# Batch 0's attention scores stay in the PSUM banks of G and U instead of being copied to ROWS[0]; batch 1's scores move to SIM and TR, and the semaphore counts are renumbered to match

A Trainium2 kernel in raw Bass, reviewed for correctness before it was run.

## The reference

~~~python
import numpy as np
import jax
import jax.numpy as jnp
def _softmax(x, axis=-1):
    return jax.nn.softmax(x, axis=axis)
def _gelu(x):
    return jax.nn.gelu(x, approximate=True)
def _silu(x):
    return jax.nn.silu(x)
def _sigmoid(x):
    return jax.nn.sigmoid(x)
def _layernorm(x, axis=-1, eps=1e-05):
    m = jnp.mean(x, axis=axis, keepdims=True)
    v = jnp.var(x, axis=axis, keepdims=True)
    return (x - m) / jnp.sqrt(v + eps)
def _scatter_add(tgt, idx, src, axis=0):
    return tgt.at[idx].add(src)
def _segment_sum(src, seg, n):
    return jax.ops.segment_sum(src, seg, n)
kernel_name = 'mk_xattn_ffn_d1_seqx_r4_c53b2c'
def setup_inputs(seed: int=0):
    np.random.seed(seed)
    _w = jnp.asarray
    def _rec_inputs():
        import jax
        import jax.numpy as jnp
        _rk = jax.random.key(seed)
        x = 0.5 + 0.2887 * jax.random.normal(jax.random.fold_in(_rk, 1), (4, 512, 512), jnp.float32)
        _lenS = 512 - jax.random.randint(jax.random.fold_in(_rk, 7), (4,), 0, max(1, 512 // 4) + 1, jnp.int32)
        _lenS2 = 512 - jax.random.randint(jax.random.fold_in(_rk, 8), (4,), 0, max(1, 512 // 4) + 1, jnp.int32)
        _ctx_512P = jax.random.normal(jax.random.fold_in(_rk, 11), (4, 16, 128), jnp.float32)
        _ctx_512c = jax.random.dirichlet(jax.random.fold_in(_rk, 511), 0.3 * jnp.ones((16,), jnp.float32), (4, 512))
        _ctx_512t = jnp.einsum('bsk,bkd->bsd', _ctx_512c, _ctx_512P)
        _ctx_512t = _ctx_512t * jax.lax.rsqrt(jnp.mean(jnp.square(_ctx_512t)) + 1e-12) * 0.953939
        ctx_512 = -0.000392918 + 0.999932 * (_ctx_512t + 0.3 * jax.random.normal(jax.random.fold_in(_rk, 611), (4, 512, 128), jnp.float32))
        return (x, ctx_512)
    x, ctx_512 = _rec_inputs()
    def _L0_xattn_setup():
        import jax, jax.numpy as jnp
        import numpy as np
        B, N, D = (16, 512, 128)
        H = 4
        TOP_K_RATIO = 0.3
        key = jax.random.key(seed)
        k1, k2, k3, k4 = jax.random.split(key, 4)
        h = jax.random.normal(k1, (B, N, D), dtype=jnp.float32)
        adj_raw = jax.random.uniform(k2, (B, N, N), dtype=jnp.float32)
        lim = 1.0 / np.sqrt(D)
        Wq = jax.random.uniform(k3, (D, D), minval=-lim, maxval=lim, dtype=jnp.float32)
        Wk = jax.random.uniform(k4, (D, D), minval=-lim, maxval=lim, dtype=jnp.float32)
        gamma_raw = jnp.float32(-0.85)
        return {'h': h, 'adj_raw': adj_raw, 'Wq': Wq, 'Wk': Wk, 'gamma_raw': gamma_raw}
    _L0_xattn_all = _L0_xattn_setup()
    _L0_xattn_in = {k: v for k, v in _L0_xattn_all.items() if k in ('Wq', 'Wk', 'gamma_raw')}
    del _L0_xattn_all
    def _L0_ffn_setup():
        import jax, jax.numpy as jnp
        import numpy as np
        EPS = 1e-05
        RMS_EPS = 1e-06
        def _rmsnorm(x):
            return x * jax.lax.rsqrt(jnp.mean(x * x, axis=-1, keepdims=True) + RMS_EPS)
        def _act_quant(x):
            scale = 127.0 / jnp.clip(jnp.max(jnp.abs(x), axis=-1, keepdims=True), EPS)
            q = jnp.round(jnp.clip(x * scale, -128.0, 127.0)) / scale
            return x + jax.lax.stop_gradient(q - x)
        def _weight_quant(w):
            scale = 1.0 / jnp.clip(jnp.mean(jnp.abs(w)), EPS)
            q = jnp.round(jnp.clip(w * scale, -1.0, 1.0)) / scale
            return w + jax.lax.stop_gradient(q - w)
        def _bitlinear(x, w):
            xq = _act_quant(_rmsnorm(x))
            wq = _weight_quant(w)
            return jnp.einsum('bsi,oi->bso', xq, wq)
        key = jax.random.key(seed)
        k1, k2, k3, k4 = jax.random.split(key, 4)
        B, S, D, F = (2, 512, 512, 2048)
        x = jax.random.normal(k1, (B, S, D), dtype=jnp.float32)
        w_gate = jax.random.normal(k2, (F, D), dtype=jnp.float32) * 0.02
        w_up = jax.random.normal(k3, (F, D), dtype=jnp.float32) * 0.02
        w_down = jax.random.normal(k4, (D, F), dtype=jnp.float32) * 0.02
        return {'x': x, 'w_gate': w_gate, 'w_up': w_up, 'w_down': w_down}
    _L0_ffn_all = _L0_ffn_setup()
    _L0_ffn_in = {k: v for k, v in _L0_ffn_all.items() if k in ('w_gate', 'w_up', 'w_down')}
    del _L0_ffn_all
    return {'x': x, 'ctx_512': ctx_512, 'L0_xattn_Wq': _L0_xattn_in['Wq'], 'L0_xattn_Wk': _L0_xattn_in['Wk'], 'L0_xattn_gamma_raw': _L0_xattn_in['gamma_raw'], 'L0_ffn_w_gate': _L0_ffn_in['w_gate'], 'L0_ffn_w_up': _L0_ffn_in['w_up'], 'L0_ffn_w_down': _L0_ffn_in['w_down']}
def reference(x, ctx_512, L0_xattn_Wq, L0_xattn_Wk, L0_xattn_gamma_raw, L0_ffn_w_gate, L0_ffn_w_up, L0_ffn_w_down):
    import jax
    import jax.numpy as jnp
    def _L0_xattn_ref(h, adj_raw, Wq, Wk, gamma_raw):
        import jax, jax.numpy as jnp
        import numpy as np
        B, N, D = (16, 512, 128)
        H = 4
        TOP_K_RATIO = 0.3
        b, n, dm = h.shape
        d = dm // H
        Q = (h @ Wq.T).reshape(b, n, H, d).transpose(0, 2, 1, 3)
        K = (h @ Wk.T).reshape(b, n, H, d).transpose(0, 2, 1, 3)
        sim = jnp.einsum('bhnd,bhmd->bnm', Q, K) / (jnp.sqrt(jnp.float32(d)) * H)
        k = max(1, int(n * TOP_K_RATIO))
        topk_vals = jax.lax.top_k(sim, k)[0]
        threshold = topk_vals[:, :, -1:]
        sparse_mask = (sim >= threshold).astype(sim.dtype)
        A_learned = jax.nn.sigmoid(sim) * sparse_mask
        A_learned = (A_learned + jnp.swapaxes(A_learned, -1, -2)) * 0.5
        gamma = jax.nn.sigmoid(gamma_raw)
        return (1.0 - gamma) * adj_raw + gamma * A_learned
    def _L0_ffn_ref(x, w_gate, w_up, w_down):
        import jax, jax.numpy as jnp
        import numpy as np
        EPS = 1e-05
        RMS_EPS = 1e-06
        def _rmsnorm(x):
            return x * jax.lax.rsqrt(jnp.mean(x * x, axis=-1, keepdims=True) + RMS_EPS)
        def _act_quant(x):
            scale = 127.0 / jnp.clip(jnp.max(jnp.abs(x), axis=-1, keepdims=True), EPS)
            q = jnp.round(jnp.clip(x * scale, -128.0, 127.0)) / scale
            return x + jax.lax.stop_gradient(q - x)
        def _weight_quant(w):
            scale = 1.0 / jnp.clip(jnp.mean(jnp.abs(w)), EPS)
            q = jnp.round(jnp.clip(w * scale, -1.0, 1.0)) / scale
            return w + jax.lax.stop_gradient(q - w)
        def _bitlinear(x, w):
            xq = _act_quant(_rmsnorm(x))
            wq = _weight_quant(w)
            return jnp.einsum('bsi,oi->bso', xq, wq)
        gate = jax.nn.silu(_bitlinear(x, w_gate))
        up = _bitlinear(x, w_up)
        return _bitlinear(gate * up, w_down)
    x = x + _L0_xattn_ref(ctx_512, _layernorm(x, axis=-1), L0_xattn_Wq, L0_xattn_Wk, L0_xattn_gamma_raw)
    x = x + _L0_ffn_ref(_layernorm(x, axis=-1), L0_ffn_w_gate, L0_ffn_w_up, L0_ffn_w_down)
    return x
_drawn_inputs = setup_inputs
def setup_inputs(seed=0):
    import zlib
    import numpy as np
    out = dict(_drawn_inputs(seed))
    spreads = {}
    factors = {}
    for name, (base, spread) in spreads.items():
        noise = np.random.default_rng([zlib.crc32(name.encode()), seed]).standard_normal(out[name].shape)
        drawn = base * np.exp(spread * noise) if base else spread * noise
        out[name] = jnp.asarray(drawn.astype(out[name].dtype))
    for name, factor in factors.items():
        out[name] = (out[name] * factor).astype(out[name].dtype)
    return out
~~~

## The kernel before

This version passed the check below.

Parts that the change does not touch are left out, as marked.

~~~python
from contextlib import ExitStack
import concourse.bass as bass
from concourse import mybir
P = 128
F32 = mybir.dt.float32
F16 = mybir.dt.float16
I32 = mybir.dt.int32
I16 = mybir.dt.int16
I8 = mybir.dt.int8
U8 = mybir.dt.uint8
ALU = mybir.AluOpType
ACT = mybir.ActivationFunctionType
AX = mybir.AxisListType
BIG = 3.0e38
UNIT = 2.0 ** -24
HEADS, TOP_K_RATIO = 4, 0.3
LN_EPS, RMS_EPS, Q_EPS = 1e-5, 1e-6, 1e-5
def build(nc, x, ctx_h, Wq, Wk, gamma_raw, w_gate, w_up, w_down, out):
    B, N, D = x.shape
    DM = ctx_h.shape[2]
    F = w_gate.shape[0]
    NT = N // P
    KD = D // P
    KF = F // P
    HF = F // 2
    TILES = B * NT
    GROUP = 2048
    K_TOP = max(1, int(N * TOP_K_RATIO))
    SIM_SCALE = 1.0 / (float(DM // HEADS) ** 0.5 * HEADS)
    AIM = K_TOP - 4.5
    START_Z = 0.525
    STEPS = (1 / 170, 1 / 250, 1 / 250, 1 / 500)
    ROUNDS = 4
    ACT_LAST = (1, 2, 3)
    BISECTIONS = 300
    WARM = 6
    assert NT == 4 and DM == P and F == 2048 and N == D == 512
    with ExitStack() as stack:
        def sb(name, shape, dt=F32):
            return stack.enter_context(nc.sbuf_tensor(name, shape, dt))
        def ps(name, shape, dt=F32):
            return stack.enter_context(nc.psum_tensor(name, shape, dt))
        def sem(name):
            return stack.enter_context(nc.semaphore(name))
        X = sb("X", [P, B, NT, D])
        C = sb("C", [P, B, NT, DM])
# ... lines 47 to 52 left out
        M = sb("M", [P, DM])
# ... lines 54 to 61 left out
        STAGE = [S0, S1, S0]
        QUANT = [WdT[:, :, :].rearrange("p k d -> p (k d)").rearrange("p (g s f) -> p g s f", g=4, s=2)]
# ... lines 64 to 77 left out
        GT = sb("GT", [P, N])
        ROWS = [sb(f"rows{k}", [P, NT, N]) for k in range(2)]
        SIG = sb("sig", [P, NT, N])
        mask = sb("mask", [P, N])
        qx = sb("qx", [P, NT, D], F16)
        xqT = sb("xqT", [P, NT, KD, P], F16)
        bnx = sb("bnx", [P, NT, 6])
        mvx = sb("mvx", [P, NT, 2])
        bns = sb("bns", [P, NT, 6])
        mvs = sb("mvs", [P, NT, 2])
        lnc = sb("lnc", [P, 4, NT])
        srch = sb("srch", [P, 8, NT])
        sd, nthr, thr_t, cs, c_fin, off, thr, ptmp = (srch[:, k, :] for k in range(8))
        m8 = sb("m8", [P, NT, 8])
        pick = sb("pick", [P, NT, 8])
# ... lines 93 to 109 left out
        G = ps("G", [P, HF])
        U = ps("U", [P, HF])
        DN = ps("DN", [P, 512])
        AT = ps("AT", [P, 512])
        SIM = ps("SIM", [P, 512])
        TR = ps("TR", [P, 512])
        def at_bank(a, j):
            return (TR, AT, SIM, TR if a else DN)[j]
        place_t = place[:, :].unsqueeze(1).to_broadcast([P, NT, 8])
        def rounds_to(a):
            return ROUNDS * a + sum(k < a for k in ACT_LAST)
        def down_bank(i):
            return (DN, AT, SIM, TR)[i % NT] if i >= TILES - NT else DN
        def last_bank(c):
            return (TR[:, 0:D // 2], G[:, 0:D // 2])[c]
        def sim_bank(a, j):
            if a == 0:
                return (SIM[:, :], TR[:, :], U[:, 0:512], U[:, 512:1024])[j]
            if a == 1:
                return (G[:, 0:512], G[:, 512:1024], U[:, 0:512], U[:, 512:1024])[j]
            return SIM[:, :]
        s_small = sem("s_small")
        s_gamin = sem("s_gamin")
        s_ctx = sem("s_ctx")
        s_ctx2 = [sem(f"s_ctx2_{k}") for k in range(2)]
        s_xin = [sem(f"s_xin{k}") for k in range(B)]
        s_win = [[sem(f"s_win{w}_{g}") for g in range(4)] for w in range(3)]
        s_const = sem("s_const")
        s_wabs_act = sem("s_wabs_act")
        s_wabs_dve = sem("s_wabs_dve")
        s_wtot = sem("s_wtot")
# ... lines 141 to 152 left out
        GT_ready = sem("GT_ready")
        sim_psum = sem("sim_psum")
        sim_ready = sem("sim_ready")
        tanh_ready = sem("tanh_ready")
        sig_ready = sem("sig_ready")
        xstat = sem("xstat")
# ... lines 159 to 165 left out
        flag_psum = sem("flag_psum")
        a_ready = sem("a_ready")
        w_ready = sem("w_ready")
        aT_psum = sem("aT_psum")
# ... lines 170 to 193 left out
        ABS_ACT = ((1,), (0, 1, 2, 3), (0, 1, 2, 3))
        n_act = [sum(len(ABS_ACT[v]) for v in range(w + 1)) for w in range(3)]
        n_dve = [4 * (w + 1) - n_act[w] for w in range(3)]
        W_ORDER = [(0, 1, 2, 3), (0, 1, 2, 3), (0, 1, 2, 3)]
# ... lines 198 to 201 left out
        def _(sp):
# ... lines 203 to 251 left out
            def store_last(c):
                sp.wait_ge(final_half, c + 1)
                f = slice(c * D // 2, (c + 1) * D // 2)
                sp.dma_start(out[B - 1, N - P:N, f], X[:, B - 1, NT - 1, f]).then_inc(s_out, 16)
            w_load(0, w_gate, 0); w_load(0, w_gate, 1); w_load(0, w_gate, 2); w_load(0, w_gate, 3)
# ... lines 257 to 269 left out
        def _(pe):
            def m_product():
                pe.wait_ge(s_small, 32)
                nc.tensor.matmul(DN[:, 0:DM], wqk[:, 0, :], wqk[:, 1, :], start=True, stop=True).then_inc(s_m, 1)
            def pre(a):
                if a == 0:
# ... lines 276 to 283 left out
            def pre_g(a):
                if a == 0:
                    pe.wait_ge(s_msb, 1)
                pe.wait_ge(hT_ready, a + 1)
                nc.tensor.matmul(AT[:, :], M[:, :], hT[:, :], start=True, stop=True).then_inc(gt_psum, 1)
            def sims(a, *js):
                for j in js:
                    if j == 0:
                        pe.wait_ge(GT_ready, a + 1)
                    if a == 1 and j >= 2:
                        pe.wait_ge(sim_ready, j + 1)
                    if a >= 2:
                        pe.wait_ge(sim_ready, NT * a + j)
                    if a >= 2 and j == 0:
                        pe.wait_ge(x1_ready, NT * (a - 1) - 1)
                    nc.tensor.matmul(sim_bank(a, j), GT[:, j * P:(j + 1) * P], hT[:, :],
                                     start=True, stop=True).then_inc(sim_psum, 1)
            def a_self(j):
                pe.wait_ge(a_ready, j + 1)
                if j == 1:
                    pe.wait_ge(GT_ready, 2)
                if j == 0:
                    pe.wait_ge(sim_ready, 2)
                if j == 2:
                    pe.wait_ge(sim_ready, 1)
                if j == 3:
                    pe.wait_ge(s_wscale, 2)
                nc.tensor.matmul(at_bank(0, j)[:, :], identf[:, :], SIG[:, j, :], start=True, stop=False)
            def a_transposed(j):
                pe.wait_ge(a_ready, NT)
                for s in range(NT):
                    last = nc.tensor.matmul(at_bank(0, j)[:, s * P:(s + 1) * P], SIG[:, s, j * P:(j + 1) * P],
                                            identf[:, :], start=False, stop=(s == NT - 1))
                last.then_inc(aT_psum, 1)
            def a_transposes(a, *js):
                pe.wait_ge(a_ready, NT * a + NT)
                for j in js:
                    if j == 1 and a + 1 < B:
                        pe.wait_ge(GT_ready, a + 2)
                    if j == 0:
                        pe.wait_ge(x1_ready, NT * a)
                    if j == 1:
                        pe.wait_ge(x1_ready, NT * a - 2)
                    if j == 2:
                        pe.wait_ge(sim_ready, NT * min(a + 2, B))
                    if j == 3:
                        pe.wait_ge(x1_ready, NT * a + 1)
                    for s in range(NT):
                        last = nc.tensor.transpose(at_bank(a, j)[:, s * P:(s + 1) * P], SIG[:, s, j * P:(j + 1) * P],
                                                   identf[:, :])
                    last.then_inc(aT_psum, 1)
            def miss_total(a):
                pe.wait_ge(miss_ready, a + 1)
                pe.wait_ge(GT_ready, min(a + 2, B))
                if a:
                    pe.wait_ge(x1_ready, NT * a - 2)
                nc.tensor.matmul(AT[:, 0:NT], onesf[:, :], miss[:, :], start=True, stop=True).then_inc(flag_psum, 1)
            def warm(n, w):
                pe.wait_ge(qx_ready, 1) if w else pe.wait_ge(xc_ready, 1)
                pe.wait_ge(sim_ready, 2 * NT)
                for k in range(n):
                    nc.tensor.matmul(U[:, 0:P], onesf[:, :], onesf[:, :], start=True, stop=True)
            def gate(u):
                i, hs = divmod(u, 2)
                b, t = divmod(i, NT)
                if hs == 0:
                    pe.wait_ge(xqT_ready[t], 16 * (b + 1))
                if i == 0:
                    pe.wait_ge(s_wt[0][2 * hs], 16)
                    pe.wait_ge(s_wt[0][2 * hs + 1], 16)
                pe.wait_ge(silu_done, u) if u else pe.wait_ge(sim_ready, NT + 2)
                for c in range(2):
                    n = 2 * hs + c
                    for k in range(KD):
                        last = nc.tensor.matmul(G[:, c * 512:(c + 1) * 512], xqT[:, t, k, :],
                                                WgT[:, 4 * n:4 * n + 4, k, :], start=(k == 0), stop=(k == KD - 1))
                last.then_inc(g_psum, 1)
            def up(u):
                i, hs = divmod(u, 2)
                t = i % NT
                pe.wait_ge(mul_done, u) if u else pe.wait_ge(sim_ready, 2 * NT)
                if i == 0:
                    pe.wait_ge(s_wt[1][2 * hs], 32)
                    pe.wait_ge(s_wt[1][2 * hs + 1], 32)
                for c in range(2):
                    n = 2 * hs + c
                    for k in range(KD):
                        last = nc.tensor.matmul(U[:, c * 512:(c + 1) * 512], xqT[:, t, k, :],
                                                WuT[:, 4 * n:4 * n + 4, k, :], start=(k == 0), stop=(k == KD - 1))
                    if u == 2 * TILES - 1 and c == 0:
                        last.then_inc(u_first, 1)
                last.then_inc(u_psum, 1)
            def down(i, hs):
                if hs == 0:
                    pe.wait_ge(hqT_ready[i % 2], 16 * (i // 2 + 1))
                if hs == 0:
# ... lines 380 to 383 left out
                    elif i <= TILES - NT:
                        pe.wait_ge(final_done, i)
                    else:
                        pe.wait_ge(x1_ready, NT * B)
                for k in range(hs * KF // 2, (hs + 1) * KF // 2):
# ... lines 389 to 392 left out
            def down_last(c):
                i = TILES - 1
                pe.wait_ge(silu_done, 2 * TILES) if c else pe.wait_ge(x1_ready, NT * B)
                for k in range(KF):
                    if c == 0 and k in (0, KF // 2):
# ... lines 398 to 402 left out
            def w_total(w):
# ... lines 404 to 407 left out
                if w == 2:
                    pe.wait_ge(x1_ready, NT)
                nc.tensor.matmul(DN[:, 0:4], onesf[:, :], wsum[:, w, :], start=True, stop=True).then_inc(s_wtot, 1)
            pe.wait_ge(s_const, 1)
            for k in range(WARM):
                nc.tensor.matmul(G[:, 0:P], onesf[:, :], onesf[:, :], start=True, stop=True)
            pe.wait_ge(s_const, 5)
            pre(0); m_product(); pre_g(0); sims(0, 0); sims(0, 1); sims(0, 2); sims(0, 3); w_total(0); pre(1); pre_g(1)
            sims(1, 0); sims(1, 1); sims(1, 2); sims(1, 3); w_total(1); miss_total(0); a_self(0)
            a_self(1); a_self(2); a_self(3); a_transposed(0); a_transposed(1); a_transposed(2); a_transposed(3); pre(2); pre_g(2); sims(2, 0); warm(8, 0)
            warm(8, 1); gate(0); up(0); miss_total(1); sims(2, 1); gate(1); w_total(2); sims(2, 2); sims(2, 3)
            a_transposes(1, 0); up(1); a_transposes(1, 1); gate(2); a_transposes(1, 2); a_transposes(1, 3); up(2)
            gate(3); up(3); pre(3); gate(4); up(4); gate(5); up(5); down(0, 0); gate(6); up(6); down(0, 1)
            gate(7); up(7); pre_g(3); gate(8); sims(3, 0); miss_total(2); sims(3, 1); up(8); sims(3, 2); gate(9)
            down(1, 0); down(1, 1); sims(3, 3); up(9); gate(10); up(10); gate(11); up(11); a_transposes(2, 0)
            a_transposes(2, 1); a_transposes(2, 2); down(2, 0); down(2, 1); gate(12); up(12); a_transposes(2, 3)
            gate(13); up(13); down(3, 0); down(3, 1); gate(14); up(14); down(4, 0); down(4, 1); gate(15); up(15)
# ... lines 425 to 432 left out
        def _(act):
            A = nc.scalar.activation
            def evac_hT(a):
                act.wait_ge(ctxT_psum, a + 1)
                if a:
                    act.wait_ge(sim_psum, NT * a)
                A(hT[:, :], AT[:, :], ACT.Copy).then_inc(hT_ready, 1)
            def evac_GT(a):
                act.wait_ge(gt_psum, a + 1)
                A(GT[:, :], AT[:, :], ACT.Copy).then_inc(GT_ready, 1)
            def sims(a, *js):
                for j in js:
                    act.wait_ge(sim_psum, NT * a + j + 1)
                    if a >= 2 and j == 0:
                        act.wait_ge(qx_ready, NT * (a - 1))
                    A(ROWS[a % 2][:, j, :], sim_bank(a, j), ACT.Copy).then_inc(sim_ready, 1)
            def tanhs(a, *js):
                for j in js:
                    act.wait_ge(sim_ready, NT * a + j + 1)
                    if a and j == 0:
                        act.wait_ge(aT_psum, NT * a)
                        if a > 1:
                            act.wait_ge(w_ready, NT * (a - 1))
                    A(SIG[:, j, :], ROWS[a % 2][:, j, :], ACT.Tanh, scale=0.5).then_inc(tanh_ready, 1)
            def counts(a, r, p):
                act.wait_ge(thr_act, 2 * (rounds_to(a) + r) + p + 1)
                if a and r == 0:
                    act.wait_ge(cnt_act, NT * rounds_to(a))
                    if a - 1 in ACT_LAST:
                        act.wait_ge(miss_ready, a)
                for j in (2 * p, 2 * p + 1):
                    A(junk_c[:, j, :].bitcast(U8) if r == ROUNDS else junk_c[:, j, :], ROWS[a % 2][:, j, :], ACT.Sign, bias=nthr[:, j:j + 1],
                      accum_out=cs[:, j:j + 1]).then_inc(cnt_act, 1)
            def centre(a, *js):
                for j in js:
                    act.wait_ge(x1_ready, NT * a + j + 1)
                    A(ROWS[a % 2][:, j, :], X[:, a, j, :], ACT.Identity, bias=sumx[:, j:j + 1],
                      scale=-float(D)).then_inc(xc_ready, 1)
            def x_squares(a, *js):
                for j in js:
                    act.wait_ge(x1_ready, NT * a + j + 1)
                    if NT * a + j >= 2:
                        act.wait_ge(ssx_ready, NT * a + j - 1)
                    A(junk_x[:, j % 2, :], X[:, a, j, :], ACT.Square, bias=sumx[:, j:j + 1], scale=-float(D),
                      accum_out=ssx[:, j:j + 1]).then_inc(ssx_ready, 1)
            def silu(u):
                i, hs = divmod(u, 2)
                b, t = divmod(i, NT)
                if u % (2 * NT) == 0:
                    act.wait_ge(xcoef, b + 1)
                act.wait_ge(g_psum, u + 1)
                if u >= 2:
                    act.wait_ge(mul_done, u - 1)
                A(sg[:, u % 2, :], G[:, :], ACT.Silu, scale=gsc[:, b % 2, t:t + 1]).then_inc(silu_done, 1)
            def squares(i):
                act.wait_ge(mul_done, 2 * i + 2)
                if i:
                    act.wait_ge(ssh_ready, i)
                if i >= 4:
                    act.wait_ge(hcoef, i - 3)
                A(junk_h[:, :], h[:, i % 2, :], ACT.Square, accum_out=ssh[:, i % 4:i % 4 + 1]).then_inc(ssh_ready, 1)
            def w_abs(w, *groups):
                for g in groups:
                    act.wait_ge(s_win[w][g], 16)
                    if w:
                        act.wait_ge(s_wabs_act, n_act[w - 1])
                    if w == 2:
                        act.wait_ge(s_wt[0][g], 16)
                    A(junk_w[w][:, g, :], STAGE[w][:, g * GROUP:(g + 1) * GROUP], ACT.Abs,
                      accum_out=wsum[:, w, g:g + 1]).then_inc(s_wabs_act, 1)
            def w_round(w, *groups):
                for g in groups:
                    act.wait_ge(s_wscale, w + 1)
                    A(QUANT[w][:, g].bitcast(I16),
                      STAGE[w][:, g * GROUP:(g + 1) * GROUP].rearrange("p (s f) -> p s f", s=2),
                      ACT.Copy, scale=ws[:, w:w + 1]).then_inc(s_wi, 1)
            def gamma_tanh():
                act.wait_ge(s_gamin, 16)
                A(gam[:, 1:2], gam[:, 0:1], ACT.Tanh, scale=0.5).then_inc(s_gam, 1)
            def m_copy():
                act.wait_ge(s_m, 1)
                A(M[:, :], DN[:, 0:DM], ACT.Copy, scale=SIM_SCALE).then_inc(s_msb, 1)
            act.preload_act_table(ACT.Silu)
            evac_hT(0); m_copy(); evac_GT(0); gamma_tanh(); sims(0, 0); sims(0, 1); sims(0, 2); sims(0, 3); w_abs(0, 1); counts(0, 0, 0)
            counts(0, 0, 1); counts(0, 1, 0); counts(0, 1, 1); evac_hT(1); counts(0, 2, 0); counts(0, 2, 1)
            counts(0, 3, 0); counts(0, 3, 1); evac_GT(1); w_abs(1, 0); w_abs(1, 1); w_abs(1, 2); w_abs(1, 3)
            sims(1, 0); sims(1, 1); sims(1, 2); tanhs(0, 0); sims(1, 3); tanhs(0, 1); tanhs(0, 2); tanhs(0, 3)
            w_round(1, 0); w_round(1, 1); counts(1, 0, 0); counts(1, 0, 1); w_round(1, 2); counts(1, 1, 0)
            counts(1, 1, 1); w_round(1, 3); counts(1, 2, 0); counts(1, 2, 1); centre(0, 0); x_squares(0, 0)
            centre(0, 1); x_squares(0, 1); centre(0, 2); x_squares(0, 2); counts(1, 3, 0); evac_hT(2)
            centre(0, 3); x_squares(0, 3); counts(1, 3, 1); evac_GT(2); counts(1, 4, 0); counts(1, 4, 1)
            tanhs(1, 0); w_abs(2, 3); w_abs(2, 0); tanhs(1, 1); sims(2, 0); w_abs(2, 1); tanhs(1, 2); silu(0)
            w_abs(2, 2); sims(2, 1); tanhs(1, 3); silu(1); sims(2, 2); w_round(2, 0); w_round(2, 1); sims(2, 3)
            w_round(2, 2); w_round(2, 3); centre(1, 0); silu(2); squares(0); counts(2, 0, 0); counts(2, 0, 1)
            silu(3); centre(1, 1); counts(2, 1, 0); counts(2, 1, 1); silu(4); counts(2, 2, 0); x_squares(1, 0)
            counts(2, 2, 1); x_squares(1, 1); centre(1, 2); centre(1, 3); silu(5); counts(2, 3, 0); squares(1)
            silu(6); counts(2, 3, 1); counts(2, 4, 0); evac_hT(3); counts(2, 4, 1); silu(7); x_squares(1, 2)
            x_squares(1, 3); evac_GT(3); sims(3, 0); sims(3, 1); silu(8); tanhs(2, 0); tanhs(2, 1); tanhs(2, 2)
            squares(2); sims(3, 2); squares(3); silu(9); tanhs(2, 3); sims(3, 3); counts(3, 0, 0); silu(10)
            silu(11); squares(4); squares(5); centre(2, 0); counts(3, 0, 1); counts(3, 1, 0); silu(12)
            centre(2, 1); counts(3, 1, 1); counts(3, 2, 0); silu(13); x_squares(2, 0); x_squares(2, 1)
            centre(2, 2); counts(3, 2, 1); counts(3, 3, 0); counts(3, 3, 1); centre(2, 3); x_squares(2, 2)
            silu(14); counts(3, 4, 0); counts(3, 4, 1); silu(15); x_squares(2, 3); squares(6); squares(7)
            silu(16); silu(17); tanhs(3, 0); silu(18); silu(19); squares(8); tanhs(3, 1); tanhs(3, 2); tanhs(3, 3)
            silu(20); silu(21); squares(9); centre(3, 0); centre(3, 1); x_squares(3, 0); x_squares(3, 1)
            centre(3, 2); centre(3, 3); x_squares(3, 2); x_squares(3, 3); silu(22); silu(23); squares(10)
            silu(24); silu(25); squares(11); silu(26); silu(27); silu(28); squares(12); squares(13); silu(29)
            silu(30); silu(31); squares(14); squares(15)
        @block.vector
        def _(dve):
            V = nc.vector
            def sim_stats(a, *js):
                for j in js:
                    dve.wait_ge(sim_ready, NT * a + j + 1)
                    V.bn_stats(bns[:, j, :], ROWS[a % 2][:, j, 0:N // 2])
                dve.drain()
                for j in js:
                    last = V.bn_aggr(mvs[:, j, :], bns[:, j, :])
                last.then_inc(simstat, 1)
            def x_stats(a, *js):
                if js[0] == 0:
                    dve.wait_ge(s_xin[a], 16)
                    if a:
                        dve.wait_ge(ln_done, a)
                for j in js:
                    V.bn_stats(bnx[:, j, :], X[:, a, j, :])
                dve.drain()
                for j in js:
                    last = V.bn_aggr(mvx[:, j, :], bnx[:, j, :])
                last.then_inc(xstat, 1)
            def rank_signs(a, j):
                dve.wait_ge(cnt_act, NT * (rounds_to(a) + ROUNDS) + j + 1)
                V.scalar_tensor_tensor(mask[:, :], junk_c[:, j, :].bitcast(U8), -BIG, ROWS[a % 2][:, j, :],
                                       ALU.mult, ALU.add)
                dve.drain()
                V.max(m8[:, j, :], mask[:, :])
                dve.drain()
            def rank(a, j):
                if a in ACT_LAST:
                    rank_signs(a, j)
                    return
                if j % 2 == 0:
                    dve.wait_ge(thr_dve, 2 * a + j // 2 + 1)
                V.tensor_scalar(mask[:, :], ROWS[a % 2][:, j, :], thr_t[:, j:j + 1], None, ALU.is_ge, ALU.add,
                                accum_out=c_fin[:, j:j + 1])
                dve.drain()
                V.scalar_tensor_tensor(mask[:, :], mask[:, :], -BIG, ROWS[a % 2][:, j, :], ALU.mult, ALU.add)
                dve.drain()
                V.max(m8[:, j, :], mask[:, :])
                dve.drain()
            def note_misses(a):
                if a in ACT_LAST:
                    V.tensor_scalar(off, cs, 0.5, N / 2 - AIM, ALU.mult, ALU.add)
                    V.scalar_tensor_tensor(c_fin, m8[:, :, 0], -1.0, nthr, ALU.mult, ALU.is_equal)
                    dve.drain()
                    V.tensor_tensor(miss[:, :], off, off, ALU.mult)
                    dve.drain()
                    V.scalar_tensor_tensor(miss[:, :], miss[:, :], 16.0, c_fin, ALU.is_gt,
                                           ALU.max).then_inc(miss_ready, 1)
                    return
                V.tensor_scalar(off, c_fin, AIM, None, ALU.subtract)
                dve.drain()
                V.tensor_tensor(miss[:, :], off, off, ALU.mult)
                dve.drain()
                V.tensor_scalar(miss[:, :], miss[:, :], 16.0, None, ALU.is_gt).then_inc(miss_ready, 1)
            def threshold(a):
                V.tensor_tensor(pick[:, :, :], place_t, off.unsqueeze(2).to_broadcast([P, NT, 8]), ALU.is_equal)
                dve.drain()
                V.tensor_tensor(pick[:, :, :], pick[:, :, :], m8[:, :, :], ALU.mult)
                dve.drain()
                V.tensor_reduce(thr, pick[:, :, :], AX.X, ALU.add)
                dve.drain()
            def masked(a, *js):
                for j in js:
                    dve.wait_ge(sig_ready, NT * a + j + 1)
                    V.scalar_tensor_tensor(SIG[:, j, :], ROWS[a % 2][:, j, :], thr[:, j:j + 1], SIG[:, j, :],
                                           ALU.is_ge, ALU.mult).then_inc(a_ready, 1)
            def x1(a, *js):
                for j in js:
                    dve.wait_ge(w_ready, NT * (a - 1) + j + 1) if a else dve.wait_ge(lnx_ready[j], 1)
                    dve.wait_ge(aT_psum, NT * a + j + 1)
                    V.scalar_tensor_tensor(X[:, a, j, :], at_bank(a, j)[:, :], 1.0, X[:, a, j, :], ALU.mult, ALU.add,
                                           accum_out=sumx[:, j:j + 1]).then_inc(x1_ready, 1)
            def x_absmax(a, *js):
                for j in js:
                    dve.wait_ge(xc_ready, NT * a + j + 1)
                    V.tensor_reduce(amx[:, j:j + 1], ROWS[a % 2][:, j, :], AX.X, ALU.max, apply_absolute_value=True)
            def x_scale(a, *js):
                c = slice(js[0], js[-1] + 1)
                dve.drain()
                V.tensor_scalar(amf[:, c], amx[:, c], D * Q_EPS * (LN_EPS * RMS_EPS) ** 0.5, 1.0 / 127.0,
                                ALU.max, ALU.mult)
                dve.drain()
                V.reciprocal(qsx[:, c], amf[:, c]).then_inc(qsx_ready, len(js))
            def general_path(a):
                dve.wait_ge(flag_psum, a + 1)
                V.tensor_reduce(flag[0:1, 0:1], AT[0:1, 0:NT], AX.X, ALU.add)
                dve.drain()
                missed = dve.value_load(flag[0:1, 0:1].bitcast(I32))
                lo, hi, mid, c, up, dl, dr = (brk[:, k, :] for k in range(7))
                rows = ROWS[a % 2]
                with dve.If(missed != 0):
                    V.tensor_reduce(lo, rows[:, :, :], AX.X, ALU.min)
                    V.tensor_reduce(hi, rows[:, :, :], AX.X, ALU.max)
                    V.tensor_reduce(dl, rows[:, :, :], AX.X, ALU.max, apply_absolute_value=True)
                    dve.drain()
                    V.tensor_scalar(dl, dl, 1e-6, 1e-37, ALU.mult, ALU.add)
                    dve.drain()
                    V.tensor_tensor(hi, dl, hi, ALU.add)
                    dve.drain()
                    with dve.Fori(0, BISECTIONS):
                        V.tensor_scalar(dl, lo, 0.5, None, ALU.mult)
                        dve.drain()
                        V.scalar_tensor_tensor(mid, hi, 0.5, dl, ALU.mult, ALU.add)
                        dve.drain()
                        for j in range(NT):
                            V.tensor_scalar(mask[:, :], rows[:, j, :], mid[:, j:j + 1], None, ALU.is_ge, ALU.add,
                                            accum_out=c[:, j:j + 1])
                            dve.drain()
                        V.tensor_scalar(up, c, float(K_TOP), None, ALU.is_ge)
                        V.tensor_scalar(dr, c, float(K_TOP), None, ALU.is_lt)
                        dve.drain()
                        V.copy_predicated(lo, up.bitcast(I32), mid)
                        V.copy_predicated(hi, dr.bitcast(I32), mid)
                        dve.drain()
                    for j in range(NT):
                        V.tensor_scalar(mask[:, :], rows[:, j, :], hi[:, j:j + 1], None, ALU.is_ge, ALU.add,
                                        accum_out=c_fin[:, j:j + 1])
                        dve.drain()
                        V.scalar_tensor_tensor(mask[:, :], mask[:, :], -BIG, rows[:, j, :], ALU.mult, ALU.add)
                        dve.drain()
                        V.max(m8[:, j, :], mask[:, :])
                        dve.drain()
                    V.tensor_scalar(off, c_fin, float(K_TOP - 8), float(K_TOP - 1), ALU.max, ALU.min)
                    dve.drain()
                    V.tensor_scalar(off, off, AIM, None, ALU.subtract)
                    dve.drain()
                    V.tensor_tensor(pick[:, :, :], place_t, off.unsqueeze(2).to_broadcast([P, NT, 8]), ALU.is_equal)
                    dve.drain()
                    V.tensor_tensor(pick[:, :, :], pick[:, :, :], m8[:, :, :], ALU.mult)
                    dve.drain()
                    V.tensor_reduce(thr, pick[:, :, :], AX.X, ALU.add)
                    dve.drain()
            def mul(u):
                i, hs = divmod(u, 2)
                dve.wait_ge(silu_done, u + 1)
                dve.wait_ge(u_psum, u + 1)
                if hs == 0 and i >= 2:
                    dve.wait_ge(hq_ready, i - 1)
                    dve.wait_ge(ssh_ready, i - 1)
                V.tensor_tensor(h[:, i % 2, hs * HF:(hs + 1) * HF], U[:, :], sg[:, u % 2, :],
                                ALU.mult).then_inc(mul_done, 1)
            def h_absmax(i):
                dve.wait_ge(mul_done, 2 * i + 2)
                V.tensor_reduce(amh[:, i % 4:i % 4 + 1], h[:, i % 2, :], AX.X, ALU.max, apply_absolute_value=True)
            def last_mul(c):
                i, u = TILES - 1, 2 * TILES - 1
                if c == 0:
                    dve.wait_ge(silu_done, u + 1)
                    dve.wait_ge(u_first, 1)
                else:
                    dve.wait_ge(u_psum, u + 1)
                m = V.tensor_tensor(h[:, i % 2, HF + c * 512:HF + (c + 1) * 512], U[:, c * 512:(c + 1) * 512],
                                    sg[:, u % 2, c * 512:(c + 1) * 512], ALU.mult)
                if c == 1:
                    m.then_inc(mul_done, 1)
            def last_absmax(q):
                i = TILES - 1
                f = (slice(0, HF), slice(HF, HF + 512), slice(HF + 512, F))[q]
                dve.drain()
                V.tensor_reduce(aml[:, q:q + 1], h[:, i % 2, f], AX.X, ALU.max, apply_absolute_value=True)
            def last_floor():
                V.tensor_copy(aml[:, 3:4], hfl[:, (B - 1) % 2, NT - 1:NT])
            def last_scale():
                i, c = TILES - 1, slice((TILES - 1) % 4, (TILES - 1) % 4 + 1)
                dve.wait_ge(hcoef, i - 3)
                dve.drain()
# ... lines 710 to 747 left out
            def w_scale(w):
# ... lines 749 to 753 left out
                V.reciprocal(ws[:, w:w + 1], wm[:, w:w + 1]).then_inc(s_wscale, 1)
            def w_abs(w, *groups):
                for g in groups:
                    dve.wait_ge(s_win[w][g], 16)
                    V.tensor_reduce(wsum[:, w, g:g + 1], STAGE[w][:, g * GROUP:(g + 1) * GROUP], AX.X, ALU.add,
                                    apply_absolute_value=True).then_inc(s_wabs_dve, 1)
            def w_quant(w, *groups):
                for g in groups:
# ... lines 762 to 770 left out
                    else:
                        dve.wait_ge(s_wi, n - 3)
                    V.tensor_scalar(q, q.bitcast(I16), 1.0, -1.0, ALU.min, ALU.max).then_inc(s_wq, 1)
            w_abs(0, 0); sim_stats(0, 0, 1); sim_stats(0, 2, 3); w_abs(0, 2); w_abs(0, 3); w_scale(0); w_quant(0, 0)
            x_stats(0, 0, 1); x_stats(0, 2, 3); w_quant(0, 1); rank(0, 0); rank(0, 1); rank(0, 2); w_scale(1)
# ... lines 776 to 801 left out
        def _(pool):
            G_ = nc.gpsimd
# ... lines 804 to 821 left out
            def sigmoids(a, *js):
                for j in js:
                    pool.wait_ge(tanh_ready, NT * a + j + 1)
                    G_.tensor_scalar(SIG[:, j, :], SIG[:, j, :], gam[:, 2:3], gam[:, 2:3],
                                     ALU.mult, ALU.add).then_inc(sig_ready, 1)
            def first_threshold(a, p):
# ... lines 828 to 834 left out
                pool.drain()
                G_.tensor_tensor(nthr[:, js], ptmp[:, js], mvs[:, js, 0], ALU.subtract).then_inc(thr_act, 1)
            def update(a, r, p):
                js = slice(2 * p, 2 * p + 2)
# ... lines 839 to 847 left out
                else:
                    pool.drain()
                    G_.tensor_scalar(thr_t[:, js], nthr[:, js], -1.0, 0.0, ALU.mult, ALU.add).then_inc(thr_dve, 1)
            def ln_coef(a):
                pool.wait_ge(xstat, 2 * a + 2)
# ... lines 853 to 867 left out
            def add_a(a, *js):
                pool.drain()
                for j in js:
                    pool.wait_ge(a_ready, NT * a + j + 1)
                    G_.tensor_tensor(X[:, a, j, :], X[:, a, j, :], SIG[:, j, :], ALU.add).then_inc(w_ready, 1)
            def x_coef(a):
                pool.wait_ge(ssx_ready, NT * a + NT)
# ... lines 875 to 946 left out
_INS = ["x", "ctx_512", "L0_xattn_Wq", "L0_xattn_Wk", "L0_xattn_gamma_raw", "L0_ffn_w_gate", "L0_ffn_w_up",
        "L0_ffn_w_down"]
def kernel(**inputs):
# ... lines 950 to 955 left out
    for name in _INS:
# ... lines 957 to 960 left out
        args.append(nc.dram_tensor(f"in_{name}", a.shape, _mybir.dt.from_np(a.dtype), kind="ExternalInput").ap())
    shape = arrays["in_x"].shape
    args.append(nc.dram_tensor("out_0", shape, _mybir.dt.float32, kind="ExternalOutput").ap())
# ... lines 964 to 967 left out
~~~

## The change

The four score tiles of batch 0 are written by the PE into the two banks of `G` and the two banks of `U`, which are idle until the FFN starts. Statistics, threshold counting, ranking, tanh and masking read them there through `scores(a, j)`, which removes four ScalarE copies from the start of the critical path. Batch 1 alternates between `SIM` and `TR` and is still copied to `ROWS[1]`. `sim_ready` now counts from batch 1, and the first writes of `G` and `U` by the FFN wait for batch 0's masked rows.

~~~diff
--- before.py
+++ after.py
@@ -123,12 +123,14 @@
         def last_bank(c):
             return (TR[:, 0:D // 2], G[:, 0:D // 2])[c]
         def sim_bank(a, j):
             if a == 0:
-                return (SIM[:, :], TR[:, :], U[:, 0:512], U[:, 512:1024])[j]
+                return (G[:, 0:512], G[:, 512:1024], U[:, 0:512], U[:, 512:1024])[j]
             if a == 1:
-                return (G[:, 0:512], G[:, 512:1024], U[:, 0:512], U[:, 512:1024])[j]
+                return (SIM[:, :], TR[:, :])[j % 2]
             return SIM[:, :]
+        def scores(a, j):
+            return ROWS[a % 2][:, j, :] if a else sim_bank(0, j)
         s_small = sem("s_small")
         s_gamin = sem("s_gamin")
         s_ctx = sem("s_ctx")
         s_ctx2 = [sem(f"s_ctx2_{k}") for k in range(2)]
@@ -290,23 +292,21 @@
                 for j in js:
                     if j == 0:
                         pe.wait_ge(GT_ready, a + 1)
                     if a == 1 and j >= 2:
-                        pe.wait_ge(sim_ready, j + 1)
+                        pe.wait_ge(sim_ready, j - 1)
                     if a >= 2:
-                        pe.wait_ge(sim_ready, NT * a + j)
+                        pe.wait_ge(sim_ready, NT * (a - 1) + j)
                     if a >= 2 and j == 0:
                         pe.wait_ge(x1_ready, NT * (a - 1) - 1)
                     nc.tensor.matmul(sim_bank(a, j), GT[:, j * P:(j + 1) * P], hT[:, :],
                                      start=True, stop=True).then_inc(sim_psum, 1)
             def a_self(j):
                 pe.wait_ge(a_ready, j + 1)
                 if j == 1:
                     pe.wait_ge(GT_ready, 2)
-                if j == 0:
-                    pe.wait_ge(sim_ready, 2)
-                if j == 2:
-                    pe.wait_ge(sim_ready, 1)
+                if j in (0, 2):
+                    pe.wait_ge(sim_ready, NT)
                 if j == 3:
                     pe.wait_ge(s_wscale, 2)
                 nc.tensor.matmul(at_bank(0, j)[:, :], identf[:, :], SIG[:, j, :], start=True, stop=False)
             def a_transposed(j):
@@ -324,9 +324,9 @@
                         pe.wait_ge(x1_ready, NT * a)
                     if j == 1:
                         pe.wait_ge(x1_ready, NT * a - 2)
                     if j == 2:
-                        pe.wait_ge(sim_ready, NT * min(a + 2, B))
+                        pe.wait_ge(sim_ready, NT * (min(a + 2, B) - 1))
                     if j == 3:
                         pe.wait_ge(x1_ready, NT * a + 1)
                     for s in range(NT):
                         last = nc.tensor.transpose(at_bank(a, j)[:, s * P:(s + 1) * P], SIG[:, s, j * P:(j + 1) * P],
@@ -339,9 +339,9 @@
                     pe.wait_ge(x1_ready, NT * a - 2)
                 nc.tensor.matmul(AT[:, 0:NT], onesf[:, :], miss[:, :], start=True, stop=True).then_inc(flag_psum, 1)
             def warm(n, w):
                 pe.wait_ge(qx_ready, 1) if w else pe.wait_ge(xc_ready, 1)
-                pe.wait_ge(sim_ready, 2 * NT)
+                pe.wait_ge(a_ready, NT)
                 for k in range(n):
                     nc.tensor.matmul(U[:, 0:P], onesf[:, :], onesf[:, :], start=True, stop=True)
             def gate(u):
                 i, hs = divmod(u, 2)
@@ -350,9 +350,9 @@
                     pe.wait_ge(xqT_ready[t], 16 * (b + 1))
                 if i == 0:
                     pe.wait_ge(s_wt[0][2 * hs], 16)
                     pe.wait_ge(s_wt[0][2 * hs + 1], 16)
-                pe.wait_ge(silu_done, u) if u else pe.wait_ge(sim_ready, NT + 2)
+                pe.wait_ge(silu_done, u) if u else pe.wait_ge(a_ready, NT)
                 for c in range(2):
                     n = 2 * hs + c
                     for k in range(KD):
                         last = nc.tensor.matmul(G[:, c * 512:(c + 1) * 512], xqT[:, t, k, :],
@@ -360,9 +360,9 @@
                 last.then_inc(g_psum, 1)
             def up(u):
                 i, hs = divmod(u, 2)
                 t = i % NT
-                pe.wait_ge(mul_done, u) if u else pe.wait_ge(sim_ready, 2 * NT)
+                pe.wait_ge(mul_done, u) if u else pe.wait_ge(a_ready, NT)
                 if i == 0:
                     pe.wait_ge(s_wt[1][2 * hs], 32)
                     pe.wait_ge(s_wt[1][2 * hs + 1], 32)
                 for c in range(2):
@@ -447,22 +447,22 @@
                         act.wait_ge(qx_ready, NT * (a - 1))
                     A(ROWS[a % 2][:, j, :], sim_bank(a, j), ACT.Copy).then_inc(sim_ready, 1)
             def tanhs(a, *js):
                 for j in js:
-                    act.wait_ge(sim_ready, NT * a + j + 1)
+                    act.wait_ge(sim_ready, NT * (a - 1) + j + 1) if a else act.wait_ge(sim_psum, j + 1)
                     if a and j == 0:
                         act.wait_ge(aT_psum, NT * a)
                         if a > 1:
                             act.wait_ge(w_ready, NT * (a - 1))
-                    A(SIG[:, j, :], ROWS[a % 2][:, j, :], ACT.Tanh, scale=0.5).then_inc(tanh_ready, 1)
+                    A(SIG[:, j, :], scores(a, j), ACT.Tanh, scale=0.5).then_inc(tanh_ready, 1)
             def counts(a, r, p):
                 act.wait_ge(thr_act, 2 * (rounds_to(a) + r) + p + 1)
                 if a and r == 0:
                     act.wait_ge(cnt_act, NT * rounds_to(a))
                     if a - 1 in ACT_LAST:
                         act.wait_ge(miss_ready, a)
                 for j in (2 * p, 2 * p + 1):
-                    A(junk_c[:, j, :].bitcast(U8) if r == ROUNDS else junk_c[:, j, :], ROWS[a % 2][:, j, :], ACT.Sign, bias=nthr[:, j:j + 1],
+                    A(junk_c[:, j, :].bitcast(U8) if r == ROUNDS else junk_c[:, j, :], scores(a, j), ACT.Sign, bias=nthr[:, j:j + 1],
                       accum_out=cs[:, j:j + 1]).then_inc(cnt_act, 1)
             def centre(a, *js):
                 for j in js:
                     act.wait_ge(x1_ready, NT * a + j + 1)
@@ -512,9 +512,9 @@
             def m_copy():
                 act.wait_ge(s_m, 1)
                 A(M[:, :], DN[:, 0:DM], ACT.Copy, scale=SIM_SCALE).then_inc(s_msb, 1)
             act.preload_act_table(ACT.Silu)
-            evac_hT(0); m_copy(); evac_GT(0); gamma_tanh(); sims(0, 0); sims(0, 1); sims(0, 2); sims(0, 3); w_abs(0, 1); counts(0, 0, 0)
+            evac_hT(0); m_copy(); evac_GT(0); gamma_tanh(); w_abs(0, 1); counts(0, 0, 0)
             counts(0, 0, 1); counts(0, 1, 0); counts(0, 1, 1); evac_hT(1); counts(0, 2, 0); counts(0, 2, 1)
             counts(0, 3, 0); counts(0, 3, 1); evac_GT(1); w_abs(1, 0); w_abs(1, 1); w_abs(1, 2); w_abs(1, 3)
             sims(1, 0); sims(1, 1); sims(1, 2); tanhs(0, 0); sims(1, 3); tanhs(0, 1); tanhs(0, 2); tanhs(0, 3)
             w_round(1, 0); w_round(1, 1); counts(1, 0, 0); counts(1, 0, 1); w_round(1, 2); counts(1, 1, 0)
@@ -542,10 +542,10 @@
         def _(dve):
             V = nc.vector
             def sim_stats(a, *js):
                 for j in js:
-                    dve.wait_ge(sim_ready, NT * a + j + 1)
-                    V.bn_stats(bns[:, j, :], ROWS[a % 2][:, j, 0:N // 2])
+                    dve.wait_ge(sim_ready, NT * (a - 1) + j + 1) if a else dve.wait_ge(sim_psum, j + 1)
+                    V.bn_stats(bns[:, j, :], scores(a, j)[:, 0:N // 2])
                 dve.drain()
                 for j in js:
                     last = V.bn_aggr(mvs[:, j, :], bns[:, j, :])
                 last.then_inc(simstat, 1)
@@ -561,9 +561,9 @@
                     last = V.bn_aggr(mvx[:, j, :], bnx[:, j, :])
                 last.then_inc(xstat, 1)
             def rank_signs(a, j):
                 dve.wait_ge(cnt_act, NT * (rounds_to(a) + ROUNDS) + j + 1)
-                V.scalar_tensor_tensor(mask[:, :], junk_c[:, j, :].bitcast(U8), -BIG, ROWS[a % 2][:, j, :],
+                V.scalar_tensor_tensor(mask[:, :], junk_c[:, j, :].bitcast(U8), -BIG, scores(a, j),
                                        ALU.mult, ALU.add)
                 dve.drain()
                 V.max(m8[:, j, :], mask[:, :])
                 dve.drain()
@@ -572,12 +572,12 @@
                     rank_signs(a, j)
                     return
                 if j % 2 == 0:
                     dve.wait_ge(thr_dve, 2 * a + j // 2 + 1)
-                V.tensor_scalar(mask[:, :], ROWS[a % 2][:, j, :], thr_t[:, j:j + 1], None, ALU.is_ge, ALU.add,
+                V.tensor_scalar(mask[:, :], scores(a, j), thr_t[:, j:j + 1], None, ALU.is_ge, ALU.add,
                                 accum_out=c_fin[:, j:j + 1])
                 dve.drain()
-                V.scalar_tensor_tensor(mask[:, :], mask[:, :], -BIG, ROWS[a % 2][:, j, :], ALU.mult, ALU.add)
+                V.scalar_tensor_tensor(mask[:, :], mask[:, :], -BIG, scores(a, j), ALU.mult, ALU.add)
                 dve.drain()
                 V.max(m8[:, j, :], mask[:, :])
                 dve.drain()
             def note_misses(a):
@@ -604,9 +604,9 @@
                 dve.drain()
             def masked(a, *js):
                 for j in js:
                     dve.wait_ge(sig_ready, NT * a + j + 1)
-                    V.scalar_tensor_tensor(SIG[:, j, :], ROWS[a % 2][:, j, :], thr[:, j:j + 1], SIG[:, j, :],
+                    V.scalar_tensor_tensor(SIG[:, j, :], scores(a, j), thr[:, j:j + 1], SIG[:, j, :],
                                            ALU.is_ge, ALU.mult).then_inc(a_ready, 1)
             def x1(a, *js):
                 for j in js:
                     dve.wait_ge(w_ready, NT * (a - 1) + j + 1) if a else dve.wait_ge(lnx_ready[j], 1)
@@ -629,13 +629,15 @@
                 V.tensor_reduce(flag[0:1, 0:1], AT[0:1, 0:NT], AX.X, ALU.add)
                 dve.drain()
                 missed = dve.value_load(flag[0:1, 0:1].bitcast(I32))
                 lo, hi, mid, c, up, dl, dr = (brk[:, k, :] for k in range(7))
-                rows = ROWS[a % 2]
+                parts = [(slice(0, NT), ROWS[a % 2][:, :, :])] if a else [
+                    (slice(2 * k, 2 * k + 2), t_[:, :].rearrange("p (j n) -> p j n", n=N)) for k, t_ in enumerate((G, U))]
                 with dve.If(missed != 0):
-                    V.tensor_reduce(lo, rows[:, :, :], AX.X, ALU.min)
-                    V.tensor_reduce(hi, rows[:, :, :], AX.X, ALU.max)
-                    V.tensor_reduce(dl, rows[:, :, :], AX.X, ALU.max, apply_absolute_value=True)
+                    for js, rows in parts:
+                        V.tensor_reduce(lo[:, js], rows, AX.X, ALU.min)
+                        V.tensor_reduce(hi[:, js], rows, AX.X, ALU.max)
+                        V.tensor_reduce(dl[:, js], rows, AX.X, ALU.max, apply_absolute_value=True)
                     dve.drain()
                     V.tensor_scalar(dl, dl, 1e-6, 1e-37, ALU.mult, ALU.add)
                     dve.drain()
                     V.tensor_tensor(hi, dl, hi, ALU.add)
@@ -645,9 +647,9 @@
                         dve.drain()
                         V.scalar_tensor_tensor(mid, hi, 0.5, dl, ALU.mult, ALU.add)
                         dve.drain()
                         for j in range(NT):
-                            V.tensor_scalar(mask[:, :], rows[:, j, :], mid[:, j:j + 1], None, ALU.is_ge, ALU.add,
+                            V.tensor_scalar(mask[:, :], scores(a, j), mid[:, j:j + 1], None, ALU.is_ge, ALU.add,
                                             accum_out=c[:, j:j + 1])
                             dve.drain()
                         V.tensor_scalar(up, c, float(K_TOP), None, ALU.is_ge)
                         V.tensor_scalar(dr, c, float(K_TOP), None, ALU.is_lt)
@@ -655,12 +657,12 @@
                         V.copy_predicated(lo, up.bitcast(I32), mid)
                         V.copy_predicated(hi, dr.bitcast(I32), mid)
                         dve.drain()
                     for j in range(NT):
-                        V.tensor_scalar(mask[:, :], rows[:, j, :], hi[:, j:j + 1], None, ALU.is_ge, ALU.add,
+                        V.tensor_scalar(mask[:, :], scores(a, j), hi[:, j:j + 1], None, ALU.is_ge, ALU.add,
                                         accum_out=c_fin[:, j:j + 1])
                         dve.drain()
-                        V.scalar_tensor_tensor(mask[:, :], mask[:, :], -BIG, rows[:, j, :], ALU.mult, ALU.add)
+                        V.scalar_tensor_tensor(mask[:, :], mask[:, :], -BIG, scores(a, j), ALU.mult, ALU.add)
                         dve.drain()
                         V.max(m8[:, j, :], mask[:, :])
                         dve.drain()
                     V.tensor_scalar(off, c_fin, float(K_TOP - 8), float(K_TOP - 1), ALU.max, ALU.min)
~~~

## The check

The check is the build for the chip, then a run in the instruction-level simulator with its race detector on. The run must end, and the outputs must be finite and agree with the reference within bounds. The ways it can end:

A. it passes
B. a data race: two accesses to the same memory (SBUF, PSUM or DRAM) that nothing orders, a PSUM bank conflict among them
C. a semaphore race: a wait that different increments can meet, or an increment or clear that is not ordered with a wait and can change what the wait sees
D. deadlock or hang: instructions wait on each other for ever, whether the build finds the cycle, the simulator stops, or the run times out
E. NaN or inf turns up in an output or on the way
F. wrong values: finite, but they differ from the reference by more than the check allows
G. a read of memory that was never written or still holds another tile's data, or an access out of bounds
H. the build refuses the kernel: no space, an operand or instruction that the hardware rules do not allow, or a check of the builder such as low-precision accumulation
I. the chip stops the program with an error

## The review, before the run

**Renumbered `sim_ready`.** ACT now increments it 12 times, for batches 1 to 3.
- PE `sims(1,2)` and `sims(1,3)` wait for 1 and 2, so SIM and TR have been evacuated before reuse.
- `sims(2,0)` waits for 4 and `sims(3,0)` for 8. Each also waits for `x1_ready` 3 and 7, which protects `at_bank(.,2)` = SIM.
- `a_self(0)` and `a_self(2)` wait for `NT`, which covers all four batch-1 evacuations.
- `a_transposes` with j == 2 waits for 8, 12 and 12, never above 12.
- `tanhs` and `sim_stats` use `NT * (a - 1) + j + 1` for a ≥ 1, which is right.

**Deadlock.** PE `sims(1,2)` needs ACT `sims(1,0)`, whose own wait is only for `sim_psum` 5. ACT `sims(1,3)` follows `tanhs(0,0)`, whose `sim_psum` wait is already met. No cycle is visible. A stale `sim_ready` wait in an omitted line would matter, but none is shown.

**Reuse of G and U.** `gate(0)`, `up(0)` and `warm` wait for `a_ready` ≥ 4. That follows `masked(0,3)`, hence `sig_ready` 4, hence `tanh_ready` 4. All batch-0 reads by ACT and DVE come before the PE overwrites. The initial warm-up matmuls on `G[:, 0:P]` are on the PE, ahead of `sims(0,0)`.

**Operands.** Each DVE instruction has at most one PSUM tensor: `mask` and `SIG` are SBUF, and so are the pointer scalars. `G` and `U` rearrange to `[P, 2, 512]`, and the `js` slices match. PSUM is only read by these consumers. ACT.Copy was an fp32 copy, so the values do not change.

**ACT and DVE on one bank.** Score tile j of batch 0 is now one PSUM bank that two engines read. The Trainium skill's PSUM page says ScalarE and VectorE may not access one bank and quadrant together, reads against reads included. Each pair therefore needs an order.
- `sim_stats(0)` against `counts(0,0,p)`: `simstat`, Pool `first_threshold`, then `thr_act` should order them (its body is partly omitted). Safe.
- `counts(0,3,p)` against `rank(0,2p)`: `thr_dve` orders them. While ACT counts U, DVE ranks G, and those are different banks.
- `tanhs(0,j)` against `masked(0,j)`: `sig_ready` orders them.
- `tanhs(0,j)` against `rank(0,j)`: nothing visible orders them.

The only new wait on that tanh is `act.wait_ge(sim_psum, j + 1)`, a PE event long past. ACT reaches it through `counts(0,3,1)`, `evac_GT(1)`, four `w_abs(1,g)` and `sims(1,0..2)`. These depend on Pool, PE and DMA, and on DVE only up to the statistics and `w_abs(0,...)`. None needs a completed `rank(0,j)`.

Before the change both engines read `ROWS[0]` in SBUF, where concurrent reads do no harm. Now `A(SIG[:, j, :], scores(a, j), ACT.Tanh...)` and the two `scores(a, j)` reads in `rank` hit the same bank and all 128 partitions.

The overlap looks real in time as well. DVE runs `rank(0,2)` and then `w_scale(1)`, which needs PE `w_total(1)`, issued after `sims(1,3)`. That one waits for ACT `sims(1,1)`. The fourth rank presumably follows, just as ACT works through `tanhs(0,0)` to `tanhs(0,3)`, so bank `U[:, 512:1024]` is the likeliest collision. `general_path(0)` has the same exposure if its branch is taken.

An order between the tanhs and the ranks is needed, and one that covers `general_path` too.

The least trusted place is `tanhs(0, ·)` beside `rank(0, ·)`. The doubt that remains is whether the race detector counts two reads of one bank as a conflict.

Chances: A 0.35, B 0.54, C 0.02, D 0.03, E 0.01, F 0.02, G 0.01, H 0.02, I 0.00.

Forecast: B.

## The result

The version failed with a data race.

~~~text
PsumBankConflict: PSUM bank conflict (core 0): Activation READ(G) and the earlier DVE READ(G) both use PSUM bank 0, partitions 0-31, and nothing orders them: the earlier instruction is DVE instruction #28 and engine Activation is only synchronized with DVE instructions through #11. Two engines may not access one 2048-byte PSUM bank within the same 32-partition quadrant at the same time, reads included and whether or not their bytes overlap (here partitions 0-127 on DVE and 0-127 on Activation): the bank is one single-ported RAM per partition and the hardware does not arbitrate. On trn2 the NEFF runs to completion and NRT reports TRAINIUM_NC_ERROR_TYPE_PSUM_COLLISION (NRT_EXEC_COMPLETED_WITH_ERR, code 1004), a colliding read can return corrupted data and a colliding Activation or DVE write is mostly dropped; measured for every pairing of a PE write, an Activation read or write and a DVE read or write in one block, clean across quadrants and across banks. Order the two with a semaphore wait, or put them on different banks. (neuron-cc's scheduler fences such pairs, in a pass concourse does not run; Tile serializes the accesses to each PSUM bank.)
Prior Instruction I-1918 : DVE TensorScalarPtr out=[dt.float32@mask_set:[[512, 128], [1, 512]]] in=[dt.float32@mask_set:[[512, 128], [1, 512]], -300000000000000000000000000000000000000, dt.float32@G_set:[[1024, 128], [1, 512]]] op0=AluOpType.mult reverse0=False op1=AluOpType.add reverse1=False apply_transpose=False is_tensor_scalar_addr=False is_scalar_tensor_tensor=True is_tensor_tensor_scan=False negate_second_output=False 
Current Instruction I-1436 : ACT Activation wait:S[sim_psum]>=1 out=[dt.float32@sig_set:[[2048, 128], [1, 512]]] in=[dt.float32@G_set:[[1024, 128], [1, 512]], 0, 0.5, 0] func=ActivationFunctionType.Tanh  update:S[tanh_ready]++1
~~~

## The repair

A later version passed the same check. Against the failing version:

~~~diff
--- before.py
+++ after.py
@@ -442,19 +442,19 @@
                 A(GT[:, :], AT[:, :], ACT.Copy).then_inc(GT_ready, 1)
             def sims(a, *js):
                 for j in js:
                     act.wait_ge(sim_psum, NT * a + j + 1)
                     if a >= 2 and j == 0:
                         act.wait_ge(qx_ready, NT * (a - 1))
                     A(ROWS[a % 2][:, j, :], sim_bank(a, j), ACT.Copy).then_inc(sim_ready, 1)
             def tanhs(a, *js):
                 for j in js:
-                    act.wait_ge(sim_ready, NT * (a - 1) + j + 1) if a else act.wait_ge(sim_psum, j + 1)
+                    act.wait_ge(sim_ready, NT * (a - 1) + j + 1) if a else act.wait_ge(simstat, j // 2 + 1)
                     if a and j == 0:
                         act.wait_ge(aT_psum, NT * a)
                         if a > 1:
                             act.wait_ge(w_ready, NT * (a - 1))
                     A(SIG[:, j, :], scores(a, j), ACT.Tanh, scale=0.5).then_inc(tanh_ready, 1)
             def counts(a, r, p):
                 act.wait_ge(thr_act, 2 * (rounds_to(a) + r) + p + 1)
                 if a and r == 0:
                     act.wait_ge(cnt_act, NT * rounds_to(a))
@@ -567,18 +567,20 @@
                 dve.drain()
                 V.max(m8[:, j, :], mask[:, :])
                 dve.drain()
             def rank(a, j):
                 if a in ACT_LAST:
                     rank_signs(a, j)
                     return
                 if j % 2 == 0:
                     dve.wait_ge(thr_dve, 2 * a + j // 2 + 1)
+                if a == 0:
+                    dve.wait_ge(tanh_ready, j + 1)
                 V.tensor_scalar(mask[:, :], scores(a, j), thr_t[:, j:j + 1], None, ALU.is_ge, ALU.add,
                                 accum_out=c_fin[:, j:j + 1])
                 dve.drain()
                 V.scalar_tensor_tensor(mask[:, :], mask[:, :], -BIG, scores(a, j), ALU.mult, ALU.add)
                 dve.drain()
                 V.max(m8[:, j, :], mask[:, :])
                 dve.drain()
             def note_misses(a):
                 if a in ACT_LAST:
~~~

## Which parts matter

Each of these was run through the same check:

- only the part of the repair at lines 451 to 451 (from `act.wait_ge(sim_ready, NT * (a - 1) + j + 1) if a else act.wait_ge(sim`) of the failing version: failed with a data race, as before
- only the part of the repair at lines 576 to 576 (from `V.tensor_scalar(mask[:, :], scores(a, j), thr_t[:, j:j + 1], None, ALU`) of the failing version: passed the check

## Why

The change makes batch 0's score tiles live in PSUM: `sim_bank(0, j)` is one 512-column half of `G` or `U`, which is one bank each. Two engines now read those banks. ScalarE reads them in `counts(0, ...)` and in `tanhs`; VectorE reads them in `sim_stats`, `rank`, `masked` and `general_path`.

The tool names the pair. The ACT instruction is Tanh with `wait:S[sim_psum]>=1`. The new wait is `act.wait_ge(sim_psum, j + 1)`, so j is 0 and the input is `G[:, 0:512]`. The prior DVE instruction multiplies `mask` by -3e38 and adds 512 columns of `G`.

That is the form of `V.scalar_tensor_tensor(mask[:, :], mask[:, :], -BIG, scores(a, j), ALU.mult, ALU.add)`. The same statement stands in `rank` and inside `general_path`. The shared bank makes it tile 0. The copy in `general_path(0)` stands later and runs only if its branch is taken, so the instruction is read here as `rank(0, 0)`.

Nothing ordered the two. `rank(0, 0)` waits for `thr_dve`, which Pool raises. ACT reaches `tanhs(0, 0)` through `counts(0, 3, 1)`, `evac_GT(1)`, the `w_abs(1, ...)` calls and `sims(1, 0)` to `sims(1, 2)`. On DVE, as far as the printed code shows, those depend only on work that stands in code before `rank(0, 0)`. The `sim_psum` count 1 that this Tanh waits for is raised by PE `sims(0, 0)` and says nothing of DVE. The message agrees: ACT is synchronized with DVE "through #11", while the read is "#28".

Before the change both reads were of `ROWS[0]` in SBUF, so no order between them was needed.

The part runs decide what matters in the repair.
- Only the ACT line, which replaces `sim_psum` by `act.wait_ge(simstat, j // 2 + 1)`, failed as before. The counts 1 and 2 of `simstat` are raised by `sim_stats(0, ...)`, ahead of every `rank`, so they cannot cover `rank`. ACT gets the order after `sim_stats` another way, since the DVE lines pass without this one; the likely path is partly in lines left out: `counts(0, ...)` waits for `thr_act`, which Pool raises after it computes `nthr` from `mvs`.
- Only the DVE lines passed: `if a == 0:` and `dve.wait_ge(tanh_ready, j + 1)` in `rank`.

The DVE wait cures the fault. `tanh_ready` is incremented by the Tanh itself, so `rank(0, j)` reads tile j only after ScalarE has finished with it. Each tile has its own bank, so Tanh of tile j+1 may run beside `rank(0, j)`. `rank(0, 3)` waits for 4, so whatever follows it on DVE, including the `general_path(0)` reads if its branch runs, comes after all four Tanhs.

The wait closes no cycle: the DVE work that ACT needs before `tanhs(0, ...)` precedes `rank(0, 0)` in code, and the run passed.

The evidence does not settle which instructions the tool numbers 11 and 28, since parts of DVE's program are left out. Nor does it show that the two reads overlapped in time; the report rests on the missing order.

## On a chip

Yes, whenever the two reads overlap: the Trainium skill's PSUM page measured ScalarE and VectorE reading one bank and quadrant together as a `PSUM_COLLISION` (status 1004), with colliding reads mostly returning wrong data. Here that could corrupt the Tanh values or the ranked scores. Whether they would overlap at this kernel's real timing is not shown.

## The review in hindsight

The review was right. The deciding step was to list ACT and DVE pairs on batch 0's banks and ask what orders each. It wrote "`tanhs(0,j)` against `rank(0,j)`: nothing visible orders them", and supported that by walking ACT's program from `counts(0,3,1)` to the Tanh and finding no dependence on a completed `rank`. The tool reported that pair.

Two details were uncertain. It called `U[:, 512:1024]` "the likeliest collision" from a guess at timing; the report came on bank 0 of `G`, with j = 0, and since it rests on the missing order it does not test that guess. It also left open whether the race detector counts two reads of one bank as a conflict; the report shows that it does.

It asked for an order between the tanhs and the ranks that covers `general_path` too. The repair that passed has DVE wait for `tanh_ready`, and so covers both the ranks and `general_path`.

## What to carry to other kernels

When operands move from SBUF to PSUM, concurrent readers on two engines that were harmless become conflicts where they share a bank and quadrant: list every TensorE, ScalarE and VectorE access per bank and quadrant, reads included, and find the wait that orders each pair. A wait on the producer's semaphore, here `sim_psum`, orders a reader after the write and says nothing of the other reader. When adding an order, check which direction also covers later accesses, and that the new wait closes no cycle: making VectorE wait for `tanh_ready` put `rank(0, j)` and all that follows it on VectorE after the Tanh of tile j, while making ScalarE wait for the earlier `simstat` left the race in place.
